# Attention score contraction padded to the full 128 partitions with zeroed rows, plus a retimed rope, split, store and normalise schedule in the first layer

A Trainium2 kernel in raw Bass, reviewed for correctness before it was run.

## The reference

~~~python
import numpy as np
import jax
import jax.numpy as jnp
def _softmax(x, axis=-1):
    return jax.nn.softmax(x, axis=axis)
def _gelu(x):
    return jax.nn.gelu(x, approximate=True)
def _silu(x):
    return jax.nn.silu(x)
def _sigmoid(x):
    return jax.nn.sigmoid(x)
def _layernorm(x, axis=-1, eps=1e-05):
    m = jnp.mean(x, axis=axis, keepdims=True)
    v = jnp.var(x, axis=axis, keepdims=True)
    return (x - m) / jnp.sqrt(v + eps)
def _scatter_add(tgt, idx, src, axis=0):
    return tgt.at[idx].add(src)
def _segment_sum(src, seg, n):
    return jax.ops.segment_sum(src, seg, n)
kernel_name = 'mk_seq_postln_d2_jaxref_r8_7caa44'
def setup_inputs(seed: int=0):
    np.random.seed(seed)
    _w = jnp.asarray
    def _L0_attn_setup():
        import jax, jax.numpy as jnp
        import numpy as np
        EMBED_DIM = 128
        NUM_HEADS = 16
        HEAD_DIM = EMBED_DIM // NUM_HEADS
        ROPE_BASE = 10000.0
        def rotate_half(x):
            d = x.shape[-1] // 2
            x1, x2 = (x[..., :d], x[..., d:])
            return jnp.concatenate((-x2, x1), axis=-1)
        key = jax.random.key(seed)
        k_x, k_wqkv, k_bqkv, k_wo, k_bo = jax.random.split(key, 5)
        C = EMBED_DIM
        x = jax.random.normal(k_x, (4, 256, C), dtype=jnp.float32)
        s = 1.0 / np.sqrt(C)
        W_qkv = jax.random.uniform(k_wqkv, (C, 3 * C), minval=-s, maxval=s, dtype=jnp.float32)
        b_qkv = jax.random.uniform(k_bqkv, (3 * C,), minval=-s, maxval=s, dtype=jnp.float32)
        W_out = jax.random.uniform(k_wo, (C, C), minval=-s, maxval=s, dtype=jnp.float32)
        b_out = jax.random.uniform(k_bo, (C,), minval=-s, maxval=s, dtype=jnp.float32)
        return {'x': x, 'W_qkv': W_qkv, 'b_qkv': b_qkv, 'W_out': W_out, 'b_out': b_out}
    _L0_attn_in = _L0_attn_setup()
    def _L0_ffn_setup():
        import jax, jax.numpy as jnp
        import numpy as np
        B, S, H = (2, 128, 128)
        E, F = (16, 64)
        G, TOPK_G, TOPK = (4, 2, 4)
        N_SHARED = 2
        ROUTE_SCALE = 1.0
        FS = N_SHARED * F
        def _gate(x, w_gate):
            T = x.shape[0]
            scores = jax.nn.sigmoid(x @ w_gate.T)
            sv = scores.reshape(T, G, E // G)
            group_scores = jax.lax.top_k(sv, 2)[0].sum(-1)
            top_groups = jax.lax.top_k(group_scores, TOPK_G)[1]
            allowed = jnp.zeros((T, G), dtype=bool).at[jnp.arange(T)[:, None], top_groups].set(True)
            masked = jnp.where(allowed[:, :, None], sv, -jnp.inf).reshape(T, E)
            _, idx = jax.lax.top_k(masked, TOPK)
            w = jnp.take_along_axis(scores, idx, axis=1)
            w = w / (w.sum(-1, keepdims=True) + 1e-06) * ROUTE_SCALE
            return (w, idx)
        def _swiglu(x, w1, w3, w2):
            return jax.nn.silu(x @ w1.T) * (x @ w3.T) @ w2.T
        key = jax.random.key(seed)
        ks = jax.random.split(key, 8)
        scale = 0.02
        return {'hidden_states': jax.random.normal(ks[0], (B, S, H), dtype=jnp.float32), 'w_gate': jax.random.normal(ks[1], (E, H), dtype=jnp.float32) * scale, 'w1_e': jax.random.normal(ks[2], (E, F, H), dtype=jnp.float32) * scale, 'w3_e': jax.random.normal(ks[3], (E, F, H), dtype=jnp.float32) * scale, 'w2_e': jax.random.normal(ks[4], (E, H, F), dtype=jnp.float32) * scale, 'w1_s': jax.random.normal(ks[5], (FS, H), dtype=jnp.float32) * scale, 'w3_s': jax.random.normal(ks[6], (FS, H), dtype=jnp.float32) * scale, 'w2_s': jax.random.normal(ks[7], (H, FS), dtype=jnp.float32) * scale}
    _L0_ffn_in = _L0_ffn_setup()
    def _L1_attn_setup():
        import jax, jax.numpy as jnp
        import numpy as np
        INV_SQRT_M = 1.0 / np.sqrt(256.0).astype(np.float32)
        def _kernel_features(x, random_matrix):
            x_proj = jnp.einsum('bhsd,dm->bhsm', x, random_matrix)
            return (jax.nn.elu(x_proj) + 1.0) * INV_SQRT_M
        key = jax.random.key(seed)
        ks = jax.random.split(key, 7)
        B, S, D, H, M = (4, 512, 128, 16, 32)
        hd = D // H
        std = 1.0 / np.sqrt(D)
        return {'x': jax.random.normal(ks[0], (B, S, D), jnp.float32), 'Wq': jax.random.normal(ks[1], (D, D), jnp.float32) * std, 'bq': jnp.zeros((D,), jnp.float32), 'Wk': jax.random.normal(ks[2], (D, D), jnp.float32) * std, 'bk': jnp.zeros((D,), jnp.float32), 'Wv': jax.random.normal(ks[3], (D, D), jnp.float32) * std, 'bv': jnp.zeros((D,), jnp.float32), 'Wo': jax.random.normal(ks[4], (D, D), jnp.float32) * std, 'bo': jnp.zeros((D,), jnp.float32), 'random_matrix': jax.random.normal(ks[5], (hd, M), jnp.float32)}
    _L1_attn_in = _L1_attn_setup()
    def _L1_ffn_setup():
        import jax, jax.numpy as jnp
        import numpy as np
        TOP_K = 2
        EPS = 1e-06
        key = jax.random.key(seed)
        ks = jax.random.split(key, 6)
        B_, T, D = (8, 256, 128)
        E, R_ = (8, 16)
        scale = 1.0 / np.sqrt(D)
        x = jax.random.normal(ks[0], (B_, T, D), dtype=jnp.float32)
        W = jax.random.normal(ks[1], (D, D), dtype=jnp.float32) * scale
        b = jax.random.normal(ks[2], (D,), dtype=jnp.float32)
        R = jax.random.normal(ks[3], (E, D), dtype=jnp.float32) * scale
        A = jax.random.normal(ks[4], (E, R_, D), dtype=jnp.float32) * scale
        B = jax.random.normal(ks[5], (D, R_), dtype=jnp.float32)[None] * jnp.ones((E, 1, 1), jnp.float32)
        B = jax.random.normal(ks[5], (E, D, R_), dtype=jnp.float32) * (1.0 / np.sqrt(R_))
        return {'x': x, 'W': W, 'b': b, 'R': R, 'A': A, 'B': B}
    _L1_ffn_in = _L1_ffn_setup()
    _d = {'L0_attn_x': _L0_attn_in['x'], 'L0_attn_W_qkv': _L0_attn_in['W_qkv'], 'L0_attn_b_qkv': _L0_attn_in['b_qkv'], 'L0_attn_W_out': _L0_attn_in['W_out'], 'L0_attn_b_out': _L0_attn_in['b_out'], 'L0_ffn_w_gate': _L0_ffn_in['w_gate'], 'L0_ffn_w1_e': _L0_ffn_in['w1_e'], 'L0_ffn_w3_e': _L0_ffn_in['w3_e'], 'L0_ffn_w2_e': _L0_ffn_in['w2_e'], 'L0_ffn_w1_s': _L0_ffn_in['w1_s'], 'L0_ffn_w3_s': _L0_ffn_in['w3_s'], 'L0_ffn_w2_s': _L0_ffn_in['w2_s'], 'L1_attn_Wq': _L1_attn_in['Wq'], 'L1_attn_bq': _L1_attn_in['bq'], 'L1_attn_Wk': _L1_attn_in['Wk'], 'L1_attn_bk': _L1_attn_in['bk'], 'L1_attn_Wv': _L1_attn_in['Wv'], 'L1_attn_bv': _L1_attn_in['bv'], 'L1_attn_Wo': _L1_attn_in['Wo'], 'L1_attn_bo': _L1_attn_in['bo'], 'L1_attn_random_matrix': _L1_attn_in['random_matrix'], 'L1_ffn_W': _L1_ffn_in['W'], 'L1_ffn_b': _L1_ffn_in['b'], 'L1_ffn_R': _L1_ffn_in['R'], 'L1_ffn_A': _L1_ffn_in['A'], 'L1_ffn_B': _L1_ffn_in['B']}
    _x0 = _d['L0_attn_x']
    _d['L0_attn_x'] = jax.random.normal(jax.random.fold_in(jax.random.key(seed), 1), (4, 512, 128), dtype=_x0.dtype)
    del _x0
    return _d
def reference(L0_attn_x, L0_attn_W_qkv, L0_attn_b_qkv, L0_attn_W_out, L0_attn_b_out, L0_ffn_w_gate, L0_ffn_w1_e, L0_ffn_w3_e, L0_ffn_w2_e, L0_ffn_w1_s, L0_ffn_w3_s, L0_ffn_w2_s, L1_attn_Wq, L1_attn_bq, L1_attn_Wk, L1_attn_bk, L1_attn_Wv, L1_attn_bv, L1_attn_Wo, L1_attn_bo, L1_attn_random_matrix, L1_ffn_W, L1_ffn_b, L1_ffn_R, L1_ffn_A, L1_ffn_B):
    def _L0_attn_ref(x, W_qkv, b_qkv, W_out, b_out):
        import jax, jax.numpy as jnp
        import numpy as np
        EMBED_DIM = 128
        NUM_HEADS = 16
        HEAD_DIM = EMBED_DIM // NUM_HEADS
        ROPE_BASE = 10000.0
        def rotate_half(x):
            d = x.shape[-1] // 2
            x1, x2 = (x[..., :d], x[..., d:])
            return jnp.concatenate((-x2, x1), axis=-1)
        B, T, C = x.shape
        H, Dh = (NUM_HEADS, HEAD_DIM)
        qkv = (x @ W_qkv + b_qkv).reshape(B, T, 3, H, Dh).transpose(2, 0, 3, 1, 4)
        q, k, v = (qkv[0], qkv[1], qkv[2])
        inv_freq = 1.0 / ROPE_BASE ** (jnp.arange(0, Dh, 2, dtype=jnp.float32) / Dh)
        freqs = jnp.arange(T, dtype=jnp.float32)[:, None] * inv_freq[None, :]
        emb = jnp.concatenate((freqs, freqs), axis=-1)
        cos, sin = (jnp.cos(emb), jnp.sin(emb))
        q = q * cos + rotate_half(q) * sin
        k = k * cos + rotate_half(k) * sin
        scale = 1.0 / np.sqrt(Dh)
        attn = jax.nn.softmax(jnp.einsum('bhqd,bhkd->bhqk', q, k) * scale, axis=-1)
        out = jnp.einsum('bhqk,bhkd->bhqd', attn, v)
        out = out.transpose(0, 2, 1, 3).reshape(B, T, C)
        return out @ W_out + b_out
    def _L0_ffn_ref(hidden_states, w_gate, w1_e, w3_e, w2_e, w1_s, w3_s, w2_s):
        import jax, jax.numpy as jnp
        import numpy as np
        B, S, H = (2, 128, 128)
        E, F = (16, 64)
        G, TOPK_G, TOPK = (4, 2, 4)
        N_SHARED = 2
        ROUTE_SCALE = 1.0
        FS = N_SHARED * F
        def _gate(x, w_gate):
            T = x.shape[0]
            scores = jax.nn.sigmoid(x @ w_gate.T)
            sv = scores.reshape(T, G, E // G)
            group_scores = jax.lax.top_k(sv, 2)[0].sum(-1)
            top_groups = jax.lax.top_k(group_scores, TOPK_G)[1]
            allowed = jnp.zeros((T, G), dtype=bool).at[jnp.arange(T)[:, None], top_groups].set(True)
            masked = jnp.where(allowed[:, :, None], sv, -jnp.inf).reshape(T, E)
            _, idx = jax.lax.top_k(masked, TOPK)
            w = jnp.take_along_axis(scores, idx, axis=1)
            w = w / (w.sum(-1, keepdims=True) + 1e-06) * ROUTE_SCALE
            return (w, idx)
        def _swiglu(x, w1, w3, w2):
            return jax.nn.silu(x @ w1.T) * (x @ w3.T) @ w2.T
        shape = hidden_states.shape
        x = hidden_states.reshape(-1, H)
        weights, idx = _gate(x, w_gate)
        combine = (jax.nn.one_hot(idx, E, dtype=x.dtype) * weights[..., None]).sum(1)
        g = jax.nn.silu(jnp.einsum('th,efh->tef', x, w1_e))
        u = jnp.einsum('th,efh->tef', x, w3_e)
        routed = jnp.einsum('tef,ehf,te->th', g * u, w2_e, combine)
        shared = _swiglu(x, w1_s, w3_s, w2_s)
        return (routed + shared).reshape(shape)
    def _L1_attn_ref(x, Wq, bq, Wk, bk, Wv, bv, Wo, bo, random_matrix):
        import jax, jax.numpy as jnp
        import numpy as np
        INV_SQRT_M = 1.0 / np.sqrt(256.0).astype(np.float32)
        def _kernel_features(x, random_matrix):
            x_proj = jnp.einsum('bhsd,dm->bhsm', x, random_matrix)
            return (jax.nn.elu(x_proj) + 1.0) * INV_SQRT_M
        B, S, D = x.shape
        hd, M = random_matrix.shape
        H = D // hd
        q = (x @ Wq + bq).reshape(B, S, H, hd).transpose(0, 2, 1, 3)
        k = (x @ Wk + bk).reshape(B, S, H, hd).transpose(0, 2, 1, 3)
        v = (x @ Wv + bv).reshape(B, S, H, hd).transpose(0, 2, 1, 3)
        q_prime = _kernel_features(q, random_matrix)
        k_prime = _kernel_features(k, random_matrix)
        kv = jnp.einsum('bhsm,bhsd->bhmd', k_prime, v)
        k_sum = k_prime.sum(axis=2)
        out = jnp.einsum('bhsm,bhmd->bhsd', q_prime, kv)
        normalizer = jnp.einsum('bhsm,bhm->bhs', q_prime, k_sum)[..., None]
        normalizer = jnp.maximum(normalizer, 1e-06)
        out = out / normalizer
        out = out.transpose(0, 2, 1, 3).reshape(B, S, D)
        return out @ Wo + bo
    def _L1_ffn_ref(x, W, b, R, A, B):
        import jax, jax.numpy as jnp
        import numpy as np
        TOP_K = 2
        EPS = 1e-06
        base_out = jnp.einsum('btd,od->bto', x, W) + b
        logits = jnp.einsum('btd,ed->bte', x, R)
        gate = jax.nn.softmax(logits, axis=-1)
        E = gate.shape[-1]
        _, idx = jax.lax.top_k(gate, TOP_K)
        mask = jax.nn.one_hot(idx, E, dtype=gate.dtype).sum(axis=-2)
        gate = gate * mask
        gate = gate / (gate.sum(axis=-1, keepdims=True) + EPS)
        h = jnp.einsum('btd,erd->bter', x, A)
        gh = gate[..., None] * h
        lora_out = jnp.einsum('bter,eor->bto', gh, B)
        return base_out + lora_out
    x = L0_attn_x
    x = _layernorm(x + _L0_attn_ref(x, L0_attn_W_qkv, L0_attn_b_qkv, L0_attn_W_out, L0_attn_b_out), axis=-1)
    x = _layernorm(x + _L0_ffn_ref(x, L0_ffn_w_gate, L0_ffn_w1_e, L0_ffn_w3_e, L0_ffn_w2_e, L0_ffn_w1_s, L0_ffn_w3_s, L0_ffn_w2_s), axis=-1)
    x = _layernorm(x + _L1_attn_ref(x, L1_attn_Wq, L1_attn_bq, L1_attn_Wk, L1_attn_bk, L1_attn_Wv, L1_attn_bv, L1_attn_Wo, L1_attn_bo, L1_attn_random_matrix), axis=-1)
    x = _layernorm(x + _L1_ffn_ref(x, L1_ffn_W, L1_ffn_b, L1_ffn_R, L1_ffn_A, L1_ffn_B), axis=-1)
    return x
_drawn_inputs = setup_inputs
def setup_inputs(seed=0):
    import zlib
    import numpy as np
    out = dict(_drawn_inputs(seed))
    spreads = {'L1_attn_bq': (0.0, 0.371),
     'L1_attn_bk': (0.0, 0.648),
     'L1_attn_bv': (0.0, 0.1),
     'L1_attn_bo': (0.0, 0.1)}
    factors = {'L0_ffn_w_gate': 3.929,
     'L0_ffn_w1_e': 5.153,
     'L0_ffn_w3_e': 4.19,
     'L0_ffn_w2_e': 3.74,
     'L0_ffn_w3_s': 3.48,
     'L0_ffn_w2_s': 2.922}
    for name, (base, spread) in spreads.items():
        noise = np.random.default_rng([zlib.crc32(name.encode()), seed]).standard_normal(out[name].shape)
        drawn = base * np.exp(spread * noise) if base else spread * noise
        out[name] = jnp.asarray(drawn.astype(out[name].dtype))
    for name, factor in factors.items():
        out[name] = (out[name] * factor).astype(out[name].dtype)
    return out
~~~

## The kernel before

This version passed the check below.

Parts that the change does not touch are left out, as marked.

~~~python
from contextlib import ExitStack
import numpy as np
import concourse.bass as bass
from concourse import mybir
P = 128
F32 = mybir.dt.float32
BF16 = mybir.dt.bfloat16
ALU = mybir.AluOpType
ACT = mybir.ActivationFunctionType
X = mybir.AxisListType.X
NB, T, D = 4, 512, 128
NT = T // P
H, DH = 16, 8
HG = 4
NG = H // HG
GROUPS = NB * NG
KROW = 72
AHEAD = 2 * HG * NT + 4
START = HG * NT + 10
E0, F0, EP = 16, 64, 8
E1, R1 = 8, 16
M1 = 32
HW = HG * DH
KVW = HW + 1
LN_EPS = 1e-5
CW = 3
EARLY = dict(w_kq=4 * D, b_rope=4, cos=T, sin=T, w_v=D, ident=P, bv_row=D)
LATE = dict(w_out=D, bout_row=D, wg=E0, reset16=NT * E0, reset8=NT * E1, w1=E0 * F0, w3=E0 * F0, w2=EP * D, w1s=D, w3s=D, w2s=D,
            wqT=D, wkT=D, wv1=D, wo1=D, rbd=H * M1, bq_rep=P, bk_rep=P, bv1_row=D, bo1_row=D, mask=HW,
            lr=E1, la=E1 * R1, lw=D, lb=D, lb_row=D)
def columns(widths):
    at, out = 0, {}
    for name, n in widths.items():
        out[name] = (at, at + n)
        at += n
    return out, at
EARLY_AT, EARLY_N = columns(EARLY)
LATE_AT, LATE_N = columns(LATE)
LATE_FIRST = LATE_AT["reset8"][1]
LATE_PIECES = 8
def program(nc, x_in, xT_in, early_in, late_in, identb_in, ones_in, stack_dram, w_dram, out):
    with ExitStack() as ctx:
        def sb(name, shape, dt=F32):
            return ctx.enter_context(nc.sbuf_tensor(name, shape, dt))
        def sem(name):
            return ctx.enter_context(nc.semaphore(name))
# ... lines 47 to 57 left out
        QS = [sb(f"QS{i}", [P, H, T], BF16) for i in range(2)]
        KS = [sb(f"KS{i}", [P, H, T], BF16) for i in range(2)]
        VA = [sb(f"VA{i}", [P, NT, H, 32]) for i in range(2)]
        probs = sb("probs", [P, 2, HG, T])
        OU = sb("OU", [P, 2, NG, T])
# ... lines 63 to 67 left out
        attn = sb("attn", [P, 2, NT, D])
        attnT = sb("attnT", [P, T])
        stats = sb("stats", [P, NT, 6])
        mv = sb("mv", [P, NB, NT, 2])
# ... lines 72 to 81 left out
        VK = sb("VK", [P, NT, NG, KVW])
        KVB = sb("KVB", [P, 2, NG, HW])
        A0, A1 = (q[:, :, :].rearrange("p h t -> p (h t)").bitcast(F32) for q in QS)
        B0, B1 = (k[:, :, :].rearrange("p h t -> p (h t)").bitcast(F32) for k in KS)
        gate_s = A0[:, 0:2 * T].rearrange("p (i t) -> p i t", t=T)
        prod = A0[:, 2 * T:4 * T].rearrange("p (i t) -> p i t", t=T)
        hid = A0[:, 4 * T:7 * T].rearrange("p (i t) -> p i t", t=T)
        eq_ = B0[:, 0:2 * T].rearrange("p (i t) -> p i t", t=T)
        ek_ = B0[:, 2 * T:4 * T].rearrange("p (i t) -> p i t", t=T)
        gh = B0[:, 6 * T:7 * T].rearrange("p (n d) -> p n d", n=NT)
        ghT = B0[:, 7 * T:8 * T]
        QF = A1.rearrange("p (i c t) -> p i c t", i=2, c=NT)
        KF = B1[:, 0:4 * T].rearrange("p (n f) -> p n f", n=NT)
        outb = B1[:, 4 * T:8 * T].rearrange("p (n d) -> p n d", d=D)
        wqR, wkR, bias_row = (probs[:, 0, i, :] for i in range(3))
        bias_parts = probs[0:1, 1, 0:3, :].rearrange("p i t -> p (i t)").bitcast(BF16)\
            .rearrange("p (q i t) -> p q i t", q=2, i=3)
        bias_stack = probs[0:3, 1, 3, :].bitcast(BF16).rearrange("p (q t) -> p q t", q=2)
        gate8 = sb("gate8", [P, NT, E1])
        rl = sb("rl", [P, 11, NT * E1])
        psum = ctx.enter_context(nc.psum_tensor("psum", [P, 8, 512], F32))
        ps = [psum[:, i, :] for i in range(8)]
        x_ld, rope_ld, table_ld, early_ld, late0_ld, late_ld, ones_ld, init_pool, init_dve, vsum_done = (
            sem(n) for n in ("x_ld", "rope_ld", "table_ld", "early_ld", "late0_ld", "late_ld", "ones_ld", "init_pool",
                             "init_dve", "vsum_done"))
        warm_set = sem("warm_set")
        res_ld = [sem(f"res_ld{b}") for b in range(NB)]
        sm_full, sm_free, s_full, exp_done, pv_done, o_evac = (
            sem(n) for n in ("sm_full", "sm_free", "s_full", "exp_done", "pv_done", "o_evac"))
        ps_full = [sem(f"ps_full{i}") for i in range(8)]
        rot0_done, rot_done, v_done, maxq_done, maxp_done, identb_ld = (
            sem(n) for n in ("rot0_done", "rot_done", "v_done", "maxq_done", "maxp_done", "identb_ld"))
        split_done = [sem(f"split_done{i}") for i in range(2)]
        parts_st = [sem(f"parts_st{i}") for i in range(2)]
        qk_ld = [[sem(f"qk_ld{i}_{g}") for g in range(NG)] for i in range(2)]
        maxrow_ld = [sem(f"maxrow_ld{i}") for i in range(2)]
        attn_done, attnT_done, resT_done, x2T_done, x3T_done = (
            sem(n) for n in ("attn_done", "attnT_done", "resT_done", "x2T_done", "x3T_done"))
        sum_done = [sem(f"sum_done{k}") for k in range(4)]
        stat_done = [sem(f"stat_done{k}") for k in range(4)]
        rstd_done = [sem(f"rstd_done{k}") for k in range(4)]
        res_done = [sem(f"res_done{k}") for k in range(4)]
        expneg_done, wfin_done, wT_done, w_st = (sem(n) for n in ("expneg_done", "wfin_done", "wT_done", "w_st"))
        cw_ld = [sem(f"cw_ld{i}") for i in range(CW)]
        tanh_done, gated_done, prod_done, hid_done, down_done = (
            sem(n) for n in ("tanh_done", "gated_done", "prod_done", "hid_done", "down_done"))
        dve_chain, pool_chain = (sem(n) for n in ("dve_chain", "pool_chain"))
        wr_done, row_done, kb_done, ks_ld, expq_done, qf_done, expk_done, kf_done, vk_done, kvb_done = (
            sem(n) for n in ("wr_done", "row_done", "kb_done", "ks_ld", "expq_done", "qf_done", "expk_done",
                             "kf_done", "vk_done", "kvb_done"))
        sums_done = [sem(f"sums_done{i}") for i in range(2)]
        floor_done, lh_done, lsub_done, lexp_done, gh_done, ghT_done, stored = (
            sem(n) for n in ("floor_done", "lh_done", "lsub_done", "lexp_done", "gh_done", "ghT_done", "stored"))
        bias_done = [sem(f"bias_done{k}") for k in range(4)]
        MISC = 7
        HALVES = GROUPS * NT * 2
        PAIRS = EP + 1
        last = NB - 1
        ropes = [("rope", 0, m) for m in range(4)] + [("rope", 1, m) for m in (0, 2)]
        RAMP = AHEAD - START
        def maxima_at(w):
            return 2 + (w % 2 == 0 and w // 2 < RAMP)
        def maxima_until(w):
            return START + 2 * (w + 1) + min(w // 2 + 1, RAMP)
        slots = [[] for _ in range(HALVES)]
        for G in range(1, GROUPS):
            w = next(w for w in range(HALVES) if maxima_until(w) >= HG * NT * (G + 1))
            slots[w].append(("maxq", G, 0))
            slots[w + (1 if G < 3 else 2)].append(("max", G, 0))
        for b in range(NB):
            w = 32 * b
            if b + 1 < NB:
                for g, at in enumerate((4, 6, 12, 14)):
                    for i in range(2):
                        slots[w + at + i].append(("load", b + 1, 2 * g + i))
                slots[w + 13].append(("val", b + 1, 0))
            if b + 2 < NB:
                for m, at in ((0, 8), (2, 18)):
                    slots[w + at].append(("rope", b + 2, m))
                slots[w + 16].append(("split", b + 2, 0))
                slots[w + 24].append(("split", b + 2, 1))
                for m, at in enumerate((20, 21, 22, 28, 29, 30)):
                    slots[w + at].append(("store", b + 2, m))
            slots[w + 11].append(("res", b, 0))
            if b:
                for i, at in enumerate((1, 3, 5, 9)):
                    slots[w + at].append(("heads", b - 1, i))
                for kind, at in (("attnT", 12), ("proj", 14), ("dev", 17), ("norm", 20), ("resT", 24)):
                    slots[w + at].append((kind, b - 1, 0))
        slots[10].append(("late", 0, 0))
        for j in range(LATE_PIECES):
            slots[32 * 2 + 17 + 2 * j].append(("late", 0, j + 1))
        for at, kind, b in ((1, "gate", 0), (16, "combine", 0), (17, "gate", 1), (31, "combine", 1)):
            slots[32 * last + at].append((kind, b, 0))
        beside = [[] for _ in range(NB * PAIRS + 12)]
        for at, kind, b, i in ((0, "gate", 2, 0), (1, "heads", 3, 0), (2, "heads", 3, 1), (3, "heads", 3, 2), (4, "heads", 3, 3),
                               (5, "wR", 0, 0), (5, "attnT", 3, 0), (6, "wR", 0, 1), (6, "proj", 3, 0), (7, "kb", 0, 0),
                               (8, "norm", 3, 0), (8, "combine", 2, 0), (8, "kb", 0, 1), (10, "resT", 3, 0),
                               (13, "gate", 3, 0), (20, "combine", 3, 0)):
            beside[at].append((kind, b, i))
        a_round = (("K", 0, 0), ("AT", 1, 0), ("K", 0, 1), ("Y1", 1, 0), ("K", 0, 2), ("ghT", 2, 0), ("K", 0, 3),
                   ("V", 0, 0), ("norm2", 1, 0), ("Y2", 2, 0), ("Q", 0, 0), ("Q", 0, 1), ("x3T", 1, 0), ("Q", 0, 2),
                   ("norm3", 2, 0), ("lg", 1, 0), ("Q", 0, 3), ("KV", 0, 0), ("O", 0, 1), ("O", 0, 0), ("OT", 0, 1),
                   ("OT", 0, 0))
        round_at = (4, 4, 5, 5, 5, 6, 6, 7, 7, 7, 8, 8, 9, 9, 9, 10, 10, 11, 12, 12, 12, 12)
        for n in range(NB):
            w = PAIRS * (n + 1)
            for at, kind in ((0, "chunk"), (1, "norm1"), (3, "x2T")):
                beside[w + at].append((kind, n, 0))
            if n + 1 < NB:
                for (kind, back, c), at in zip(a_round, round_at):
                    if n >= back:
                        beside[w + at].append((kind, n - back, c))
        layer2 = [s for one in beside[NB * PAIRS:] for s in one]
        del beside[NB * PAIRS:]
# ... lines 197 to 199 left out
        uses = [[] for _ in range(8)]
        in_misc = ("rope", "val", "max", "heads", "attnT", "proj", "resT", "gate", "combine", "wR", "kb", "x2T")
        uses[MISC] = [s for one in [[("val", 0, 0), ("max", 0, 0)]] + slots for s in one if s[0] in in_misc]
        for s in ropes:
            uses[s[2]].append(s)
        for i in range(NB * PAIRS):
            uses[i % 2].append(("gate_e", i, 0))
            uses[2 + i % 2].append(("up_e", i, 0))
        for b in range(NB):
            uses[5].append(("y_e", b, 0))
        bank_for = {"K": 2, "Q": 0, "V": 4, "KV": 5, "O": 5, "OT": 5, "AT": 7, "Y1": 4, "x3T": 7, "lg": 5, "ghT": 7, "Y2": 6, "x2T": 7}
        swap = 0
        for one in beside + [layer2]:
            for kind, b, c in one:
# ... lines 214 to 217 left out
                elif (kind, b, c) in crowded:
                    swap = (swap + 1) % 3
                    bank = (6, 7, 4)[swap]
                    if kind == "lg":
                        bank, swap = 6, 1
                else:
                    bank = bank_for[kind] + (c % 2 if kind in ("K", "Q", "O", "OT") else 0)
                uses[bank].append((kind, b, c))
                if kind == "lg":
                    uses[7].append(("lh", b, 0))
        turn = {u: (bank, n) for bank in range(8) for n, u in enumerate(uses[bank])}
        def read_out(u):
            kind, b, c = u
            if kind == "up_e":
                n, p = divmod(b, PAIRS)
                return (hid_done, b + 1) if p == EP else (prod_done, n * EP + p + 1)
            return {"rope": (rot_done, 2 * (b - 1) + c // 2 + 1) if b else (rot0_done, c + 1), "val": (v_done, b + 1),
                    "max": (maxp_done, b + 1),
                    "heads": (attn_done, NT * b + c + 1), "attnT": (attnT_done, b + 1), "proj": (sum_done[0], b + 1),
                    "resT": (resT_done, b + 1), "gate": (expneg_done, b + 1), "combine": (wT_done, b + 1),
                    "gate_e": (gated_done, b + 1), "y_e": (sum_done[1], b + 1),
                    "x2T": (x2T_done, b + 1), "wR": (wr_done, c + 1),
                    "kb": (row_done, c + 1), "Q": (qf_done, 4 * b + c + 1), "K": (kf_done, 4 * b + c + 1),
                    "V": (vk_done, b + 1), "KV": (kvb_done, b + 1), "O": (sums_done[c % 2], b + 1),
                    "OT": (floor_done, b + 1) if c else (attn_done, NB * NT + b + 1),
                    "AT": (attnT_done, NB + b + 1), "Y1": (sum_done[2], b + 1), "x3T": (x3T_done, b + 1),
                    "lg": (lsub_done, b + 1), "lh": (lh_done, b + 1), "ghT": (ghT_done, b + 1),
                    "Y2": (sum_done[3], b + 1)}[kind]
        def sm_bank(u):
            return ps[(4, 5, 0, 1, 2, 3)[u % 6] if u < HG * NT else 4 + u % 2]
        def bank_of(u):
            return ps[turn[u][0]]
# ... lines 250 to 253 left out
        def wait_full(eng, u):
            bank, n = turn[u]
            eng.wait_ge(ps_full[bank], n + 1 - sum(v[0] == "y_e" for v in uses[bank][:n]))
        def fullness(u):
            return ps_full[turn[u][0]]
        block = ctx.enter_context(nc.Block())
        @block.sync
        def _(sp):
            sp.dma_start(xT[:, 0:T], xT_in[:, 0:T]).then_inc(rope_ld, 16)
            for a, z_, done in (("w_kq", "w_kq", rope_ld), ("b_rope", "sin", table_ld), ("w_v", "bv_row", early_ld)):
                cols = slice(EARLY_AT[a][0], EARLY_AT[z_][1])
                sp.dma_start(early[:, cols], early_in[:, cols]).then_inc(done, 16)
            sp.dma_start(xT[:, T:2 * T], xT_in[:, T:2 * T]).then_inc(x_ld, 16)
            def store_part(b, i, p):
                sp.wait_ge(split_done[i], 3 * b + p + 1)
                rows_ = stack_dram[b, i].rearrange("(x y d) h t -> x y d h t", x=3, y=3)
                rows_ = rows_[p] if i == 0 else rows_[:, p]
                sp.dma_start(rows_.rearrange("c d h t -> (d h) c t"),
                             parts[:, i, p, :].unsqueeze(1).to_broadcast([P, 3, T])).then_inc(parts_st[i], 16)
            def load_stack(b, g, i):
                sp.wait_ge(parts_st[i], 48 * (b + 1))
                if b >= 2:
                    sp.wait_ge(s_full, 32 * (b - 2) + 8 * (g + 1))
                h0, h1 = HG * g, HG * (g + 1)
                sp.dma_start((KS, QS)[i][b % 2][0:KROW, h0:h1, :], stack_dram[b, i, :, h0:h1, :])\
                    .then_inc(qk_ld[b % 2][g], 16)
            def load_max(G):
                sp.wait_ge(maxp_done, G + 1)
                g = G % NG
                dst = QS[(G // NG) % 2][KROW:KROW + 3, HG * g:HG * (g + 1), :]
                sp.dma_start(dst.rearrange("i h (q t) -> i (h q) t", q=NT), maxp[:, G % 2, :])\
                    .then_inc(maxrow_ld[G % 2], 16)
            def load_res(b):
                sp.dma_start(res[:, b * NT:(b + 1) * NT, :], x_in[b * T:(b + 1) * T, :].rearrange("(n p) d -> p n d", p=P))\
                    .then_inc(res_ld[b], 16)
            def load_late(j):
                if j == 0:
                    sp.dma_start(late[:, 0:LATE_FIRST], late_in[:, 0:LATE_FIRST]).then_inc(late0_ld, 16)
                    return
                n = LATE_N - LATE_FIRST
                c0, c1 = (LATE_FIRST + n * (j - 1 + k) // LATE_PIECES for k in range(2))
                sp.dma_start(late[:, c0:c1], late_in[:, c0:c1]).then_inc(late_ld, 16)
            def store_weights(b):
                sp.wait_ge(wT_done, b + 1)
                sp.dma_start(w_dram[b], wT[:, :].unsqueeze(1).to_broadcast([E0, 8, T])).then_inc(w_st, 16)
            def load_weights(j):
                b, p = divmod(j, EP)
                if p == 0:
                    sp.wait_ge(w_st, 16 * (b + 1))
                if j >= CW:
                    b0, p0 = divmod(j - CW, EP)
                    sp.wait_ge(hid_done, b0 * PAIRS + p0 + 1)
                src = w_dram[b, 2 * p:2 * p + 2].rearrange("e r t -> (e r) t").unsqueeze(1).to_broadcast([16, 8, T])
                sp.dma_start(cw[:, j % CW, :], src).then_inc(cw_ld[j % CW], 16)
            sp.dma_start(identb[:, :], identb_in).then_inc(identb_ld, 16)
            for i in range(2):
                sp.dma_start(KS[i][KROW:KROW + 3, :, :], ones_in).then_inc(ones_ld, 16)
            for p in range(3):
                for i in range(2):
                    store_part(0, i, p)
            for g in range(NG):
                for i in range(2):
                    load_stack(0, g, i)
            sp.dma_start(xT[:, 2 * T:], xT_in[:, 2 * T:]).then_inc(x_ld, 16)
            load_max(0)
            for i in range(2):
                for p in range(3):
                    store_part(1, i, p)
            for w in range(HALVES):
                for kind, a, m in slots[w]:
                    if kind == "max":
                        load_max(a)
                    if kind == "store":
                        store_part(a, m // 3, m % 3)
                    if kind == "load":
                        load_stack(a, m // 2, m % 2)
                    if kind == "res":
                        load_res(a)
# ... lines 332 to 335 left out
            for j in range(NB * EP):
                if j == 12:
                    sp.wait_ge(kb_done, 2)
                    for i in range(3):
                        sp.dma_start(bias_stack[i:i + 1, :, :], bias_parts[0:1, :, i, :]).then_inc(ks_ld, 16)
                if j in (13, 23):
                    store_weights((13, 23).index(j) + 2)
                load_weights(j)
            for b in range(NB):
                sp.wait_ge(res_done[3], b + 1)
                sp.dma_start(out[b * T:(b + 1) * T, :].rearrange("(n p) d -> p n d", p=P),
                             outb[:, b * NT:(b + 1) * NT, :]).then_inc(stored, 16)
            sp.wait_ge(stored, 16 * NB)
        @block.gpsimd
        def _(pool):
            n = [0]
            def link(ins):
                n[0] += 1
                ins.then_inc(pool_chain, 1)
                pool.wait_ge(pool_chain, n[0])
            def tt(o, a, b, op):
                return nc.gpsimd.tensor_tensor(out=o, in0=a, in1=b, op=op)
            def rope_split(b, i):
                v = rot[:, 2 * i, :]
                pool.wait_ge(rot_done, 2 * (b - 1) + i + 1)
                pool.wait_ge(parts_st[i], 48 * b)
                link(tt(v, v, c_["cos"], ALU.mult))
                link(tt(rot[:, 2 * i + 1, :], rot[:, 2 * i + 1, :], c_["sin"], ALU.mult))
                link(tt(v, v, rot[:, 2 * i + 1, :], ALU.add))
                nc.gpsimd.tensor_scalar(parts[:, i, 0, :], v, 1.0, None, ALU.mult).then_inc(split_done[i], 1)
            def rest_split(b, i):
                v = rot[:, 2 * i, :]
                pool.wait_ge(split_done[i], 3 * b + 1)
                link(tt(v, v, parts[:, i, 0, :], ALU.subtract))
                nc.gpsimd.tensor_scalar(parts[:, i, 1, :], v, 1.0, None, ALU.mult).then_inc(split_done[i], 1)
                pool.wait_ge(split_done[i], 3 * b + 2)
                tt(parts[:, i, 2, :], v, parts[:, i, 1, :], ALU.subtract).then_inc(split_done[i], 1)
            def deviation(k, b):
                pool.wait_ge(stat_done[k], b + 1)
                link(nc.gpsimd.tensor_scalar(var[:, b, :], mv[:, b, :, 1], LN_EPS, None, ALU.add))
                tt(rstd[:, b, :], var[:, b, :], minus_half[:, :], ALU.pow).then_inc(rstd_done[k], 1)
            def add_row(name, k, b):
                v = res[:, b * NT:(b + 1) * NT, :]
                tt(v, v, c_[name].unsqueeze(1).to_broadcast([P, NT, D]), ALU.add).then_inc(bias_done[k], 1)
            def beside_pool(kind, a, m):
                if kind == "rope" and m % 2 == 0 and a:
                    rope_split(a, m // 2)
                if kind == "split":
                    rest_split(a, m)
                if kind == "dev" or kind == "norm" and a == last:
                    deviation(0, a)
                if kind == "norm1":
                    deviation(1, a)
                if kind == "norm2":
                    deviation(2, a)
                if kind == "norm3":
                    deviation(3, a)
                if kind == "x2T":
                    pool.wait_ge(x2T_done, a + 1)
                    add_row("bo1_row", 2, a)
                if kind == "x3T":
                    pool.wait_ge(x3T_done, a + 1)
                    add_row("lb_row", 3, a)
            link(nc.gpsimd.memset(minus_half[:, :], -0.5))
            nc.gpsimd.memset(warm_in[:, :], 0.0).then_inc(warm_set, 1)
            for i in range(2):
                link(nc.gpsimd.memset(VA[i][:, :, :, DH + 1:], 0.0))
                nc.gpsimd.memset(VA[i][:, :, :, DH:DH + 1], 1.0).then_inc(init_pool, 1)
                pool.wait_ge(init_pool, i + 1)
            link(nc.gpsimd.memset(onesb[:, :], 1.0))
            nc.gpsimd.memset(VK[:, :, :, :], 1.0).then_inc(init_pool, 1)
            pool.wait_ge(init_pool, 3)
            pool.wait_ge(table_ld, 16)
            for i in range(2):
                beside_pool("rope", 1, 2 * i)
                beside_pool("split", 1, i)
            for w in range(HALVES):
                for s in slots[w]:
                    beside_pool(*s)
                if w % 32 == 27:
                    pool.wait_ge(late0_ld, 16)
                    pool.wait_ge(res_ld[w // 32], 16)
                    add_row("bout_row", 0, w // 32)
            for one in beside + [layer2]:
                for s in one:
                    beside_pool(*s)
        @block.tensor
        def _(pe):
            mm = nc.tensor.matmul
            tr = nc.tensor.transpose
            def scores_for_max(u):
                G, i = divmod(u, HG * NT)
                b, h, qt = G // NG, HG * (G % NG) + i // NT, i % NT
                if i == 0:
                    pe.wait_ge(qk_ld[b % 2][G % NG], 32 * (b // 2 + 1))
                if G == 0 and u >= 6:
                    pe.wait_ge(sm_free, u - 5)
                if G:
                    pe.wait_ge(sm_free, u - 3 if u < HG * NT + 2 else u - 1)
                mm(sm_bank(u)[:, :], QS[b % 2][0:KROW, h, qt * P:(qt + 1) * P], KS[b % 2][0:KROW, h, :],
                   start=True, stop=True).then_inc(sm_full, 1)
            def scores(w):
# ... lines 438 to 440 left out
                if w == 0:
                    pe.wait_ge(ones_ld, 32)
                    pe.wait_ge(sm_free, HG * NT)
                if kt == 0 and hf == 0:
                    pe.wait_ge(maxrow_ld[G % 2], 16 * (G // 2 + 1))
                if w >= 2:
                    pe.wait_ge(exp_done, w - 1)
                for j in range(2):
                    h = HG * (G % NG) + 2 * hf + j
                    last_ = mm(ps[2 * hf + j][:, :], KS[b % 2][0:KROW + 3, h, kt * P:(kt + 1) * P],
                               QS[b % 2][0:KROW + 3, h, :], start=True, stop=True)
                last_.then_inc(s_full, 1)
            def values(n, half):
# ... lines 454 to 456 left out
                if half == 0:
                    pe.wait_ge(exp_done, 2 * n + 2)
                    if n % (NG * NT) == 0:
                        pe.wait_ge(v_done, b + 1)
                        pe.wait_ge(init_pool, 2)
                    if kt == 0 and G:
                        pe.wait_ge(o_evac, G)
                for j in range(HG):
                    h = HG * (G % NG) + j
                    last_ = mm(ps[6][32 * j:32 * j + 32, q], VA[b % 2][:, kt, h, :], probs[:, n % 2, j, q],
                               start=(kt == 0 and half == 0), stop=(kt == NT - 1), tile_position=(0, 32 * j),
                               skip_group_check=True)
                if half:
# ... lines 470 to 475 left out
            def beside_pe(kind, b, m):
                if kind in ("norm", "norm1", "norm2", "norm3", "chunk", "load", "split", "store", "late", "res", "maxq", "dev"):
                    return
                u = (kind, b, m)
# ... lines 480 to 496 left out
                if kind in ("resT", "x2T", "x3T"):
                    pe.wait_ge(res_done[("resT", "x2T", "x3T").index(kind)], b + 1)
                if kind == "gate":
                    pe.wait_ge(resT_done, b + 1)
# ... lines 501 to 607 left out
            def keep_warm(count):
                for _ in range(count):
                    mm(ps[6][:, :], warm_in[:, 0:P], warm_in[:, :], start=True, stop=True)
            pe.wait_ge(warm_set, 1)
            keep_warm(11)
            pe.wait_ge(rope_ld, 32)
# ... lines 614 to 685 left out
        def _(act):
# ... lines 687 to 700 left out
            def beside_act(kind, a, m):
# ... lines 702 to 719 left out
                if kind in ("attnT", "AT"):
# ... lines 721 to 723 left out
                    if kind == "AT" and not a:
                        wait_full(act, ("proj", last, 0))
                    if kind == "attnT" and a:
                        wait_full(act, ("proj", a - 1, 0))
                    fn(attnT[:, :], bank_of(u)[:, :], ACT.Copy).then_inc(attnT_done, 1)
                if kind in ("resT", "x2T", "x3T"):
                    wait_full(act, u)
                    if kind == "x2T":
                        act.wait_ge(down_done, (a + 1) * PAIRS)
                    fn(xT[:, a * T:(a + 1) * T], bank_of(u)[:, :], ACT.Copy)\
                        .then_inc({"resT": resT_done, "x2T": x2T_done, "x3T": x3T_done}[kind], 1)
                if kind == "gate":
                    wait_full(act, u)
# ... lines 737 to 804 left out
        def _(dve):
            V = nc.vector
# ... lines 807 to 811 left out
            def after(ins):
# ... lines 813 to 815 left out
                yield
                dve.wait_ge(dve_chain, at)
            urgent, routing = [], []
            def step(count):
# ... lines 820 to 834 left out
            def add_residual(k, b, y):
                dve.wait_ge(*((res_done[0] if k == 1 else bias_done[k]), b + 1))
                if k == 0 and b >= 2:
                    dve.wait_ge(res_done[0], b - 1)
                if k == 1 and b:
                    dve.wait_ge(res_done[1], b)
                if k == 2:
                    dve.wait_ge(*((res_done[3], b - 1) if b >= 2 else (res_done[0], b + 3)))
                if k == 3:
                    dve.wait_ge(res_done[2], b + 1)
# ... lines 845 to 861 left out
            def normalise(k, b):
                dve.wait_ge(rstd_done[k], b + 1)
                target = outb if k == 3 else res
                for t in range(NT):
# ... lines 866 to 869 left out
                    yield
            def top(tile, vals, m8, k, e, at, reset):
                thr = m8[:, :, k - 1:k].to_broadcast([P, NT, e])
                gt, eq, inc, le = (r3(at + i, e, tile) for i in range(4))
# ... lines 874 to 961 left out
            def beside_dve(kind, a, m):
# ... lines 963 to 972 left out
                if kind == "heads":
                    wait_full(dve, u)
                    if a >= 2 and m == 0:
                        wait_full(dve, ("attnT", a - 2, 0))
                    v = bank_of(u)[:, :].rearrange("p (h c) -> p h c", c=32)
                    link(V.reciprocal(rden[:, m, :], v[:, :, DH]))
# ... lines 979 to 989 left out
                if kind in ("norm", "norm1", "norm2", "norm3", "resT", "x2T", "x3T", "combine", "ghT"):
                    finish(kind in ("combine", "ghT"))
                if kind[:4] == "norm":
                    urgent.append(normalise(int(kind[4:] or 0), a))
                if kind == "gate":
                    routing.append(route(a))
                if kind == "kb":
                    wait_full(dve, u)
# ... lines 998 to 1006 left out
                if kind == "K":
                    i = 4 * a + m
                    dve.wait_ge(expk_done, i + 1)
                    if a and m == 0:
                        wait_full(dve, ("KV", a - 1, 0))
                    V.scalar_tensor_tensor(out=KF[:, m, :], in0=ek_[:, i % 2, :], scalar=1.0, in1=bank_of(u)[:, :],
# ... lines 1013 to 1022 left out
                if kind == "Q":
                    i = 4 * a + m
                    dve.wait_ge(expq_done, i + 1)
                    if a >= 2 and m == 0:
                        wait_full(dve, ("O", a - 2, 0))
                    V.scalar_tensor_tensor(out=QF[:, a % 2, m, :], in0=eq_[:, i % 2, :], scalar=1.0, in1=bank_of(u)[:, :],
                                           op0=ALU.min, op1=ALU.max).then_inc(qf_done, 1)
                    step(3)
                if kind == "KV":
# ... lines 1032 to 1038 left out
                    step(8)
                if kind == "OT" and m == 1:
                    wait_full(dve, u)
                    V.tensor_scalar(rt[:, 20, :], bank_of(u)[:, 0:NT * H], 256e-6, None, ALU.max).then_inc(floor_done, 1)
                    step(1)
                    dve.wait_ge(floor_done, a + 1)
                    link(V.reciprocal(rt[:, 21, :], rt[:, 20, :]))
                if kind == "OT" and m == 0:
                    wait_full(dve, u)
                    if a >= 2:
                        wait_full(dve, ("AT", a - 2, 0))
                    tt(attn[:, a % 2, :, :].rearrange("p t (h d) -> p t h d", d=DH),
                       bank_of(u)[:, :].rearrange("p (t h d) -> p t h d", t=NT, d=DH),
                       rt[:, 21, :].rearrange("p (t h) -> p t h", h=H).unsqueeze(3).to_broadcast([P, NT, H, DH]),
                       ALU.mult).then_inc(attn_done, 1)
                    step(8)
                if kind == "lg":
                    wait_full(dve, u)
                    lg = bank_of(u)[:, 0:NT * E1].rearrange("p (t e) -> p t e", e=E1)
                    mx = rl[:, 2, 0:NT]
                    link(V.tensor_reduce(out=mx, in_=lg, axis=X, op=ALU.max))
                    tt(r3(0, E1, rl), lg, mx.unsqueeze(2).to_broadcast([P, NT, E1]), ALU.subtract).then_inc(lsub_done, 1)
                    routing.append(lora_gates(a))
            V.memset(minus1[:, :], -1.0).then_inc(init_dve, 1)
            dve.wait_ge(table_ld, 16)
            for i in range(2):
                for m in (2 * i, 2 * i + 1):
                    wait_full(dve, ("rope", 0, m))
                    V.scalar_tensor_tensor(out=rot[:, m, :], in0=ps[m][:, :], scalar=c_["b_rope"][:, m:m + 1],
                                           in1=c_["cos"] if m % 2 == 0 else c_["sin"],
                                           op0=ALU.add, op1=ALU.mult).then_inc(rot0_done, 1)
                dve.wait_ge(rot0_done, 2 * i + 2)
                tt(rot[:, 2 * i, :], rot[:, 2 * i, :], rot[:, 2 * i + 1, :], ALU.add).then_inc(vsum_done, 1)
            for i in range(2):
                dve.wait_ge(split_done[i], 1)
                tt(rot[:, 2 * i, :], rot[:, 2 * i, :], parts[:, i, 0, :], ALU.subtract).then_inc(vsum_done, 1)
            for i in range(2):
                dve.wait_ge(split_done[i], 2)
                tt(parts[:, i, 2, :], rot[:, 2 * i, :], parts[:, i, 1, :], ALU.subtract).then_inc(split_done[i], 1)
            dve.wait_ge(early_ld, 16)
            beside_dve("val", 0, 0)
            for u in range(START):
                reduce_scores(u)
                if u == HG * NT - 1:
                    beside_dve("maxq", 0, 0)
                    finish()
            u = START
            for w in range(HALVES):
                for _ in range(maxima_at(w)):
# ... lines 1088 to 1090 left out
                    step(2)
                for s in slots[w]:
                    beside_dve(*s)
                    if s[0] == "maxq" and s[1] < 3:
                        finish()
            for i in range(NB * PAIRS):
# ... lines 1097 to 1107 left out
                if p == EP:
                    V.scalar_tensor_tensor(out=hid[:, i % 3, :], in0=h_, scalar=0.5, in1=bank_of(u)[:, :],
                                           op0=ALU.mult, op1=ALU.mult).then_inc(hid_done, 1)
                else:
                    tt(prod[:, i % 2, :], h_, bank_of(u)[:, :], ALU.mult).then_inc(prod_done, 1)
                    step(2)
# ... lines 1114 to 1125 left out
def kernel(**inputs):
# ... lines 1127 to 1174 left out
    args = [nc.dram_tensor(k, v.shape, mybir.dt.from_np(v.dtype), kind="ExternalInput").ap() for k, v in arrays.items()]
    stack_dram = nc.dram_tensor("stack_dram", (NB, 2, 9 * DH, H, T), BF16, kind="Internal").ap()
    w_dram = nc.dram_tensor("w_dram", (NB, E0, 8, T), F32, kind="Internal").ap()
    out = nc.dram_tensor("out_y", (NB * T, D), F32, kind="ExternalOutput").ap()
# ... lines 1179 to 1182 left out
~~~

## The change

The score matmuls contract over all 128 partitions instead of 75. The 72 stack rows stay at the bottom, the three row-maximum and ones rows move to partitions 125 to 127, and everything between is zero. GpSimd and VectorE clear the upper halves of the two `KS` and two `QS` buffers once at the start, and the loads that follow wait for those clears. The rope, split and store steps of later batches move a little earlier, and the first batch's normalise and transpose move later, so that work is spread more evenly over the slots.

~~~diff
--- before.py
+++ after.py
@@ -13,9 +13,10 @@
 H, DH = 16, 8
 HG = 4
 NG = H // HG
 GROUPS = NB * NG
-KROW = 72
+KROW = 125
+SROW = 72
 AHEAD = 2 * HG * NT + 4
 START = HG * NT + 10
 E0, F0, EP = 16, 64, 8
 E1, R1 = 8, 16
@@ -103,9 +104,9 @@
         ps = [psum[:, i, :] for i in range(8)]
         x_ld, rope_ld, table_ld, early_ld, late0_ld, late_ld, ones_ld, init_pool, init_dve, vsum_done = (
             sem(n) for n in ("x_ld", "rope_ld", "table_ld", "early_ld", "late0_ld", "late_ld", "ones_ld", "init_pool",
                              "init_dve", "vsum_done"))
-        warm_set = sem("warm_set")
+        warm_set, pad_pool, pad_dve = (sem(n) for n in ("warm_set", "pad_pool", "pad_dve"))
         res_ld = [sem(f"res_ld{b}") for b in range(NB)]
         sm_full, sm_free, s_full, exp_done, pv_done, o_evac = (
             sem(n) for n in ("sm_full", "sm_free", "s_full", "exp_done", "pv_done", "o_evac"))
         ps_full = [sem(f"ps_full{i}") for i in range(8)]
@@ -155,19 +156,19 @@
                     for i in range(2):
                         slots[w + at + i].append(("load", b + 1, 2 * g + i))
                 slots[w + 13].append(("val", b + 1, 0))
             if b + 2 < NB:
-                for m, at in ((0, 8), (2, 18)):
+                for m, at in ((0, 7), (2, 16)):
                     slots[w + at].append(("rope", b + 2, m))
-                slots[w + 16].append(("split", b + 2, 0))
-                slots[w + 24].append(("split", b + 2, 1))
-                for m, at in enumerate((20, 21, 22, 28, 29, 30)):
+                slots[w + 14].append(("split", b + 2, 0))
+                slots[w + 22].append(("split", b + 2, 1))
+                for m, at in enumerate((18, 19, 20, 26, 27, 28)):
                     slots[w + at].append(("store", b + 2, m))
             slots[w + 11].append(("res", b, 0))
             if b:
                 for i, at in enumerate((1, 3, 5, 9)):
                     slots[w + at].append(("heads", b - 1, i))
-                for kind, at in (("attnT", 12), ("proj", 14), ("dev", 17), ("norm", 20), ("resT", 24)):
+                for kind, at in (("attnT", 12), ("proj", 14), ("dev", 17), ("norm", 28 if b == 1 else 20), ("resT", 30 if b == 1 else 24)):
                     slots[w + at].append((kind, b - 1, 0))
         slots[10].append(("late", 0, 0))
         for j in range(LATE_PIECES):
             slots[32 * 2 + 17 + 2 * j].append(("late", 0, j + 1))
@@ -271,12 +272,17 @@
                 sp.dma_start(rows_.rearrange("c d h t -> (d h) c t"),
                              parts[:, i, p, :].unsqueeze(1).to_broadcast([P, 3, T])).then_inc(parts_st[i], 16)
             def load_stack(b, g, i):
                 sp.wait_ge(parts_st[i], 48 * (b + 1))
+                if b < 2 and g == 0:
+                    if i:
+                        sp.wait_ge(*((pad_pool, 3) if b else (pad_dve, 1)))
+                    else:
+                        sp.wait_ge(pad_pool, b + 1)
                 if b >= 2:
                     sp.wait_ge(s_full, 32 * (b - 2) + 8 * (g + 1))
                 h0, h1 = HG * g, HG * (g + 1)
-                sp.dma_start((KS, QS)[i][b % 2][0:KROW, h0:h1, :], stack_dram[b, i, :, h0:h1, :])\
+                sp.dma_start((KS, QS)[i][b % 2][0:SROW, h0:h1, :], stack_dram[b, i, :, h0:h1, :])\
                     .then_inc(qk_ld[b % 2][g], 16)
             def load_max(G):
                 sp.wait_ge(maxp_done, G + 1)
                 g = G % NG
@@ -306,8 +312,9 @@
                 src = w_dram[b, 2 * p:2 * p + 2].rearrange("e r t -> (e r) t").unsqueeze(1).to_broadcast([16, 8, T])
                 sp.dma_start(cw[:, j % CW, :], src).then_inc(cw_ld[j % CW], 16)
             sp.dma_start(identb[:, :], identb_in).then_inc(identb_ld, 16)
             for i in range(2):
+                sp.wait_ge(pad_pool, i + 1)
                 sp.dma_start(KS[i][KROW:KROW + 3, :, :], ones_in).then_inc(ones_ld, 16)
             for p in range(3):
                 for i in range(2):
                     store_part(0, i, p)
@@ -397,15 +404,21 @@
                     pool.wait_ge(x3T_done, a + 1)
                     add_row("lb_row", 3, a)
             link(nc.gpsimd.memset(minus_half[:, :], -0.5))
             nc.gpsimd.memset(warm_in[:, :], 0.0).then_inc(warm_set, 1)
+            pool.wait_ge(warm_set, 1)
+            for i, v in enumerate((B0, B1)):
+                nc.gpsimd.memset(v[P // 2:P, :], 0.0).then_inc(pad_pool, 1)
+                pool.wait_ge(pad_pool, i + 1)
             for i in range(2):
                 link(nc.gpsimd.memset(VA[i][:, :, :, DH + 1:], 0.0))
                 nc.gpsimd.memset(VA[i][:, :, :, DH:DH + 1], 1.0).then_inc(init_pool, 1)
                 pool.wait_ge(init_pool, i + 1)
             link(nc.gpsimd.memset(onesb[:, :], 1.0))
             nc.gpsimd.memset(VK[:, :, :, :], 1.0).then_inc(init_pool, 1)
             pool.wait_ge(init_pool, 3)
+            nc.gpsimd.memset(A1[P // 2:P, :], 0.0).then_inc(pad_pool, 1)
+            pool.wait_ge(pad_pool, 3)
             pool.wait_ge(table_ld, 16)
             for i in range(2):
                 beside_pool("rope", 1, 2 * i)
                 beside_pool("split", 1, i)
@@ -1059,8 +1072,10 @@
                     link(V.tensor_reduce(out=mx, in_=lg, axis=X, op=ALU.max))
                     tt(r3(0, E1, rl), lg, mx.unsqueeze(2).to_broadcast([P, NT, E1]), ALU.subtract).then_inc(lsub_done, 1)
                     routing.append(lora_gates(a))
             V.memset(minus1[:, :], -1.0).then_inc(init_dve, 1)
+            V.memset(A0[P // 2:P, :], 0.0).then_inc(pad_dve, 1)
+            dve.wait_ge(pad_dve, 1)
             dve.wait_ge(table_ld, 16)
             for i in range(2):
                 for m in (2 * i, 2 * i + 1):
                     wait_full(dve, ("rope", 0, m))
~~~

## The check

The check is the build for the chip, then a run in the instruction-level simulator with its race detector on. The run must end, and the outputs must be finite and agree with the reference within bounds. The ways it can end:

A. it passes
B. a data race: two accesses to the same memory (SBUF, PSUM or DRAM) that nothing orders, a PSUM bank conflict among them
C. a semaphore race: a wait that different increments can meet, or an increment or clear that is not ordered with a wait and can change what the wait sees
D. deadlock or hang: instructions wait on each other for ever, whether the build finds the cycle, the simulator stops, or the run times out
E. NaN or inf turns up in an output or on the way
F. wrong values: finite, but they differ from the reference by more than the check allows
G. a read of memory that was never written or still holds another tile's data, or an access out of bounds
H. the build refuses the kernel: no space, an operand or instruction that the hardware rules do not allow, or a check of the builder such as low-precision accumulation
I. the chip stops the program with an error

## The review, before the run

**Zero rows.** `KROW = 125` makes the maximum pass read rows 0:125 and the score pass rows 0:128.
- Rows 0:72 come from `load_stack`, now cut by `SROW`, which matches the `9 * DH` rows of `stack_dram`.
- Rows 72:125 come only from the memsets on `[P // 2:P]`.
- Rows 125:128 come from `ones_in` for KS and `load_max` for QS.
- All four buffers are cleared: B0, B1 and A1 on GpSimd, A0 on VectorE. Each F32 view spans 4096 words, the whole `H*T` bf16 row. No row is left unwritten, and zero times zero adds nothing.

**Clear against load.** The clears overlap stack rows 64:72 and rows 125:128, so every load must follow them.
- KS ones: `sp.wait_ge(pad_pool, i + 1)`. B0 is increment 1 and B1 is increment 2.
- `load_stack(0,0,0)` waits for `pad_pool` 1, and `(0,0,1)` for `pad_dve` 1.
- `load_stack(1,0,0)` waits for `pad_pool` 2, and `(1,0,1)` for 3, which is A1.
- Later groups follow in sync program order.
- `load_max(0)` comes after all batch-0 loads. The first `load_max` into QS[1] is G=4 at slot 23, after the slot-5 wait.

**Clear against PE read.** PE waits for `qk_ld` ≥ 32 per group. Both DMAs behind that count were issued after sync had waited for the clears, so the order carries through. `ones_ld` 32 and `maxrow_ld` are waited for as before.

**Semaphores.** `pad_pool` gets three increments from one engine, each waited for before the next. `pad_dve` gets one. The GpSimd clears sit behind only its own waits, so the new sync waits close no cycle. The visible semaphores number a little over 100.

**Later batches.** Batches 2 and 3 rewrite only rows 0:72 and 125:128, so the zeros survive. The visible aliases of A0, A1, B0 and B1 (`gate_s`, `hid`, `KF`, `outb` among them) are written after the attention slots. The maximum pass stops at row 125, so `load_max` still does not touch what it reads.

**Schedule, by numbers.** The `max` slots for G=1 to 9 are 3, 9, 16, 23, 31, 39, 47, 55 and 63.
- Bank 7 in block 0: max1 3, rope 7, max2 9, val 13, max3 16, rope 16, max4 23, max5 31. This is the old order.
- Bank 7 in block 1: heads 33/35/37, max6 39, rope 39, heads 41, attnT 44, val 45, proj 46, max7 47, rope 48, max8 55, resT 62, max9 63. This is also the old order.
- Sync stores at 18–20 and 26–28 keep their place around the max loads at 16, 23 and 31. Block 1 is the same around 55 and 63.
- GpSimd changes order once: rope(3,2) at 48 now precedes dev(0) at 49. It needs `rot_done` 6 and `parts_st[1]` 144, from stores at 26–28, and neither depends on dev.

**Late normalise.** Norm(0) enters `urgent` at 60, and `finish` at resT 62 completes it together with maxq9 from 61, before max9 at 63. PE's resT waits for `res_done[0]`; its `rstd_done` comes from slot 49. The next residual, proj(1), is at 78.

**Least trusted.** Slots 16 and 39 now hold both a `max` and a `rope` in bank 7. PE must wait inside the slot for `maxp_done` before the rope matmul. That is safe if PE has already issued that slot's scores and maxima before its side work. That loop is not shown, but slot 97 already pairs `heads` with `gate` the same way, with maxima still running. The second doubt is that slot 52 no longer forces `statistics(0, 0)` to finish. `statistics(0, 0)` still gets four steps per slot from 47 on, ahead of maxq8 at 53.

**Numerics and legality.** Sums are unchanged. A 64-partition memset at partition 64 and a 125-row contraction look legal, and DMA can land on partition 125.

Chances: A 84, B 4, C 1, D 5, E 1, F 2, G 1, H 2, I 0.

Forecast: A

## The result

The version passed the check. It also gave the right result on a Trainium2 chip.

## An earlier try

An earlier version of this change failed with a data race:

~~~text
RaceCondition: Serialization hazard (Pool instruction with Q7 core 4 writing SBUF partitions 64-79 then Pool instruction with Q7 core 0 writing SBUF partitions 64-79): the earlier instruction is Pool instruction #6 and engine Pool is only synchronized with Pool instructions through #5 when the current instruction issues; two Q7 cores both reading, or both writing, the same 16 SBUF partitions at the same time can corrupt data and hang the Pool engine (seen on trn2 hardware). Make the Pool engine wait for the earlier instruction's completion before it issues the current one.
Earlier instruction:
I-330 :  PL Memset wait:S[pool_chain]>=1 out=[dt.bfloat16@warm_in_set:[[512, 128], [1, 512]]] mode=Const constant=0  update:S[warm_set]++1
Current instruction:
I-331 :  PL Memset out=[dt.float32@KS0_set+262144:[[4096, 64], [1, 4096]]] mode=Const constant=0  update:S[pad_pool]++1
~~~

From that version to this one:

~~~diff
--- before.py
+++ after.py
@@ -399,18 +399,19 @@
                     deviation(3, a)
                 if kind == "x2T":
                     pool.wait_ge(x2T_done, a + 1)
                     add_row("bo1_row", 2, a)
                 if kind == "x3T":
                     pool.wait_ge(x3T_done, a + 1)
                     add_row("lb_row", 3, a)
             link(nc.gpsimd.memset(minus_half[:, :], -0.5))
             nc.gpsimd.memset(warm_in[:, :], 0.0).then_inc(warm_set, 1)
+            pool.wait_ge(warm_set, 1)
             for i, v in enumerate((B0, B1)):
                 nc.gpsimd.memset(v[P // 2:P, :], 0.0).then_inc(pad_pool, 1)
                 pool.wait_ge(pad_pool, i + 1)
             for i in range(2):
                 link(nc.gpsimd.memset(VA[i][:, :, :, DH + 1:], 0.0))
                 nc.gpsimd.memset(VA[i][:, :, :, DH:DH + 1], 1.0).then_inc(init_pool, 1)
                 pool.wait_ge(init_pool, i + 1)
             link(nc.gpsimd.memset(onesb[:, :], 1.0))
             nc.gpsimd.memset(VK[:, :, :, :], 1.0).then_inc(init_pool, 1)
~~~

## Which parts matter

Each of these was run through the same check:

- the change without its part at lines 310 to 401 (from `sp.dma_start(KS[i][KROW:KROW + 3, :, :], ones_in).then_inc(ones_ld, 16`) of the kernel before: read memory that it had not written, or went out of bounds ("RuntimeError: Attempt to read data for sbuf tensor KS0 (id: 16) accessed memory that's partially uninitialized")
- the change without its part at lines 408 to 1063 (from `pool.wait_ge(table_ld, 16)`) of the kernel before: deadlocked ("DeadlockException: Deadlock detected! / simulate(): machine quiescent with 57 timeline(s) still parked — deadlock: /   core 0 I-3306: parked on SemWait { wait: SyncWait { sync_type: semaphore, id: 130, ant_name: Some("ps_full7"), wait_mode: sem_ge_imm, wait_value: Some(2), wait_reg: None }, receive_overhead_ns: 8 }")

## Why

The version holds because every padding row is cleared before anything reads it, and each Pool clear is ordered against its neighbours. Two of these points are decided by runs.

**The padding rows must be written.** With `KROW = 125` the maximum pass reads rows 0:125 and the score pass 0:128. `load_stack` fills only `[0:SROW]`, that is 0:72, and rows 125:128 come from `ones_in` and `load_max`. Rows 72:125 have no writer except the clears on `[P // 2:P]`. The run without the part at lines 310 to 401 had no B0 and B1 clears, and it failed with "Attempt to read data for sbuf tensor KS0 (id: 16) accessed memory that's partially uninitialized". B0 is the float32 view of `KS[0]`. Later batches rewrite only 0:72 and 125:128, so one clear per buffer is enough.

**The clears must be spaced from other Pool work.** The earlier try lacked `pool.wait_ge(warm_set, 1)`. Its `warm_in` memset covered all 128 partitions, so Q7 core 4 wrote partitions 64-79. The next memset started at partition 64, where the message has Q7 core 0 writing 64-79. The two write different tensors, yet the checker refused them, because two cores were writing the same 16 partitions unordered.

The new line closes this. The neighbouring clears are closed as well:
- `pool.wait_ge(pad_pool, i + 1)` follows B0 and B1.
- The existing `pool.wait_ge(init_pool, 3)` precedes A1.
- `pool.wait_ge(pad_pool, 3)` follows A1.

Dropping any of these later waits was not run.

**Loads must follow clears.** The clears also cover stack rows 64:72 and rows 125:128. A load that landed first would be overwritten with zeros.
- The ones DMAs wait for `pad_pool` 1 and 2.
- The first batch-0 loads wait for `pad_pool` 1 and `pad_dve` 1.
- The first batch-1 loads wait for `pad_pool` 2 and 3.

Later groups follow in sync's program order. PE waits for `qk_ld` of 32 per group, and both DMAs behind that count come after the clears. Removing only these sync waits was not run.

**The counts must be met.** The run without the part at lines 408 to 1063 lost the A1 and A0 clears, and with them `pad_pool` 3 and `pad_dve` 1. In code order, sync passes `load_stack(0, 0, 0)` and then waits for `pad_dve` 1 inside `load_stack(0, 0, 1)`. That increment never comes. PE's first `scores_for_max` waits for `qk_ld` 32 with only 16 available.

Bank 7 is first used by `("val", 0, 0)` and then by `("max", 0, 0)`, so the parked wait for `ps_full7` of 2 is a reader of the second use. The message names only that wait. That its root is `pad_dve` is read from the code. In the passing version the clears wait on no other engine, so no cycle runs through them.

**Schedule.** The moved `rope` entries keep bank 7's order. At slots 16 and 39 the `max` entry was appended first, and the old slots 18 and 40 also came after it. `resT` of batch 0 at slot 62 still lies between the `max` entries at 55 and 63. No run isolates the retiming, and part of the PE and DVE loops is left out above. Only the pass of the whole version supports it.

The evidence does not settle whether `dve.wait_ge(pad_dve, 1)` on VectorE is needed, or what the change does to the run time.

## On a chip

This version also gave the right result on a Trainium2 chip, so the simulator pass is backed by a chip run, although one right result does not show that no rare timing can go wrong. The checker's message says that the Pool hazard of the earlier try was seen on trn2 hardware and can corrupt data and hang the engine. Nothing shown gives timings.

## The review in hindsight

The forecast was right. The deciding steps were the row accounting, "Rows 72:125 come only from the memsets", and the pairing of each load with its clear and semaphore value. The two runs with a part left out failed at these points; for the second, the root is read from the code.

There is one real gap. The review says of the clears that "`pad_pool` gets three increments from one engine, each waited for before the next", and that a "64-partition memset at partition 64" looks legal. It never asks what orders the first clear after the Pool instruction before it. That was the fault of the earlier try. The line that closes it, `pool.wait_ge(warm_set, 1)`, is in the printed change and is not mentioned. Neither are Pool's own waits around the A1 clear: the unchanged one for `init_pool` 3 before it and the new one for `pad_pool` 3 after it. The review treated the Pool waits as a matter of counts and cycles, not of Q7 cores that share partitions.

The distrust was placed on slots 16 and 39, and second on slot 52. The pass of the whole version found nothing wrong there. The retiming was not run alone.

## What to carry to other kernels

When a GpSimd instruction starts at a partition other than 0, check the Pool instruction before it and the one after it for a completion wait, even if they touch different tensors. The earlier try shows that two Q7 cores writing the same 16 partitions unordered is enough to fail the check. The Trainium skill's GPSIMD Engine Reference says that consecutive Pool instructions are not a barrier between cores. When a contraction is widened over padding rows, list the writer of every row of both operands, and check that each new wait has its increment.
